# A change to a kernel

A Trainium2 kernel in Tile. Each change is traced through the code before it is run; then its result is given, and at the end why.

## The reference

~~~python
import numpy as np
import jax
import jax.numpy as jnp
def _softmax(x, axis=-1):
    return jax.nn.softmax(x, axis=axis)
def _gelu(x):
    return jax.nn.gelu(x, approximate=True)
def _silu(x):
    return jax.nn.silu(x)
def _sigmoid(x):
    return jax.nn.sigmoid(x)
def _layernorm(x, axis=-1, eps=1e-05):
    m = jnp.mean(x, axis=axis, keepdims=True)
    v = jnp.var(x, axis=axis, keepdims=True)
    return (x - m) / jnp.sqrt(v + eps)
def _scatter_add(tgt, idx, src, axis=0):
    return tgt.at[idx].add(src)
def _segment_sum(src, seg, n):
    return jax.ops.segment_sum(src, seg, n)
kernel_name = 'mk_gnn_preln_d1_gnn_r8_98e71b'
def setup_inputs(seed: int=0):
    np.random.seed(seed)
    _w = jnp.asarray
    def _rec_inputs():
        import jax
        import jax.numpy as jnp
        _gk = jax.random.key(seed)
        x = -0.0005121 + 1.001 * jax.random.normal(jax.random.fold_in(_gk, 1), (12500, 64), jnp.float32)
        _s = jax.random.randint(jax.random.fold_in(_gk, 2), (100000,), 0, 12500, jnp.int32)
        _d = jax.random.randint(jax.random.fold_in(_gk, 3), (100000,), 0, 12500, jnp.int32)
        _loop = jnp.arange(12500, dtype=jnp.int32)
        src = jnp.concatenate([_s, _d, _loop])
        dst = jnp.concatenate([_d, _s, _loop])
        _o = jnp.argsort(dst, stable=True)
        src = src[_o]
        dst = dst[_o]
        edge_weight1 = jax.random.uniform(jax.random.fold_in(_gk, 12), (212500, 1), jnp.float32, 0.0, 0.999999)
        return (x, src, dst, edge_weight1)
    x, src, dst, edge_weight1 = _rec_inputs()
    def _L0_gnn_setup():
        import jax, jax.numpy as jnp
        import numpy as np
        N_NODES = 6250
        N_EDGES = 100000
        NODE_NF = 64
        HIDDEN_NF = 128
        def _linear_params(key, fan_in, fan_out):
            kw, kb = jax.random.split(key)
            bound = 1.0 / np.sqrt(fan_in)
            W = jax.random.uniform(kw, (fan_in, fan_out), minval=-bound, maxval=bound, dtype=jnp.float32)
            b = jax.random.uniform(kb, (fan_out,), minval=-bound, maxval=bound, dtype=jnp.float32)
            return (W, b)
        key = jax.random.key(seed)
        ks = jax.random.split(key, 8)
        h = jax.random.normal(ks[0], (N_NODES, NODE_NF), dtype=jnp.float32)
        row = jax.random.randint(ks[1], (N_EDGES,), 0, N_NODES)
        col = jax.random.randint(ks[2], (N_EDGES,), 0, N_NODES)
        dist = jax.random.uniform(ks[3], (N_EDGES, 1), dtype=jnp.float32)
        eW1, eb1 = _linear_params(ks[4], 2 * NODE_NF + 1, HIDDEN_NF)
        eW2, eb2 = _linear_params(ks[5], HIDDEN_NF, HIDDEN_NF)
        nW1, nb1 = _linear_params(ks[6], HIDDEN_NF + NODE_NF, HIDDEN_NF)
        nW2, nb2 = _linear_params(ks[7], HIDDEN_NF, NODE_NF)
        return {'h': h, 'row': row, 'col': col, 'dist': dist, 'eW1': eW1, 'eb1': eb1, 'eW2': eW2, 'eb2': eb2, 'nW1': nW1, 'nb1': nb1, 'nW2': nW2, 'nb2': nb2}
    _L0_gnn_all = _L0_gnn_setup()
    _L0_gnn_in = {k: v for k, v in _L0_gnn_all.items() if k in ('eW1', 'eb1', 'eW2', 'eb2', 'nW1', 'nb1', 'nW2', 'nb2')}
    del _L0_gnn_all
    return {'x': x, 'src': src, 'dst': dst, 'edge_weight1': edge_weight1, 'L0_gnn_eW1': _L0_gnn_in['eW1'], 'L0_gnn_eb1': _L0_gnn_in['eb1'], 'L0_gnn_eW2': _L0_gnn_in['eW2'], 'L0_gnn_eb2': _L0_gnn_in['eb2'], 'L0_gnn_nW1': _L0_gnn_in['nW1'], 'L0_gnn_nb1': _L0_gnn_in['nb1'], 'L0_gnn_nW2': _L0_gnn_in['nW2'], 'L0_gnn_nb2': _L0_gnn_in['nb2']}
def reference(x, src, dst, edge_weight1, L0_gnn_eW1, L0_gnn_eb1, L0_gnn_eW2, L0_gnn_eb2, L0_gnn_nW1, L0_gnn_nb1, L0_gnn_nW2, L0_gnn_nb2):
    import jax
    import jax.numpy as jnp
    def _L0_gnn_ref(h, row, col, dist, eW1, eb1, eW2, eb2, nW1, nb1, nW2, nb2):
        import jax, jax.numpy as jnp
        import numpy as np
        N_NODES = 6250
        N_EDGES = 100000
        NODE_NF = 64
        HIDDEN_NF = 128
        def _linear_params(key, fan_in, fan_out):
            kw, kb = jax.random.split(key)
            bound = 1.0 / np.sqrt(fan_in)
            W = jax.random.uniform(kw, (fan_in, fan_out), minval=-bound, maxval=bound, dtype=jnp.float32)
            b = jax.random.uniform(kb, (fan_out,), minval=-bound, maxval=bound, dtype=jnp.float32)
            return (W, b)
        edge_in = jnp.concatenate([h[row], h[col], dist], axis=1)
        e = jax.nn.silu(edge_in @ eW1 + eb1)
        e = jax.nn.silu(e @ eW2 + eb2)
        agg = jax.ops.segment_sum(e, row, num_segments=h.shape[0])
        node_in = jnp.concatenate([h, agg], axis=1)
        out = jax.nn.silu(node_in @ nW1 + nb1) @ nW2 + nb2
        return out
    h = jnp.maximum(_layernorm(x, axis=-1), 0.0)
    x = x + _L0_gnn_ref(h, src, dst, edge_weight1, L0_gnn_eW1, L0_gnn_eb1, L0_gnn_eW2, L0_gnn_eb2, L0_gnn_nW1, L0_gnn_nb1, L0_gnn_nW2, L0_gnn_nb2)
    return x
_drawn_inputs = setup_inputs
def setup_inputs(seed=0):
    import zlib
    import numpy as np
    out = dict(_drawn_inputs(seed))
    spreads = {}
    factors = {'edge_weight1': 43.543, 'L0_gnn_eb1': 2.706, 'L0_gnn_nb1': 4.602}
    for name, (base, spread) in spreads.items():
        noise = np.random.default_rng([zlib.crc32(name.encode()), seed]).standard_normal(out[name].shape)
        drawn = base * np.exp(spread * noise) if base else spread * noise
        out[name] = jnp.asarray(drawn.astype(out[name].dtype))
    for name, factor in factors.items():
        out[name] = (out[name] * factor).astype(out[name].dtype)
    return out
~~~

## The kernel

This version passes the check below. Parts that the changes do not touch are left out, as marked.

~~~python
import itertools
from contextlib import ExitStack
import concourse.bass as bass
import concourse.tile as tile
from concourse import mybir
from concourse._compat import with_exitstack
from concourse.masks import make_identity
F32 = mybir.dt.float32
F32R = mybir.dt.float32r
F16 = mybir.dt.float16
BF16 = mybir.dt.bfloat16
I32 = mybir.dt.int32
AF = mybir.ActivationFunctionType
OP = mybir.AluOpType
# ... lines 15 to 17 left out
P = 128
L = 125
WL = 60
STEP = 25
SPAN = 3 * STEP + WL
FEW = 12
HB = 64
BLK = 1024
HALF = BLK // 2
TB = BLK // P
PAIR = 2 * BLK
G = 4
W = 144
# ... lines 31 to 33 left out
ENDS = [P * sum(n for n, _, _ in LEVELS[: w + 1]) for w in range(len(LEVELS))]
SURE = [end - spare for end, (_, _, spare) in zip(ENDS, LEVELS)]
ROWS = ENDS[-1]
CAP = ROWS // P
FIRST = 4
ZP, ZB = 96, 5
# ... lines 40 to 43 left out
def rows_of(ap, parts):
    return bass.AP(tensor=ap.tensor, offset=ap.offset, ap=[[0, parts], [1, ap.shape[-1]]])
def halves(ap):
    return ap.bitcast(F32R)
@with_exitstack
def tile_gnn(ctx: ExitStack, tc: tile.TileContext, x, src, dst, ew, eW1, eb1, eW2, eb2, nW1, nb1, nW2, nb2, out):
    nc = tc.nc
    N, D = x.shape
    H = eW2.shape[0]
    E = src.shape[0]
    assert D == 64 and H == P and N % L == 0
    NB = N // L
    assert NB % G == 0 and NB <= P
    NP = -(-E // PAIR)
# ... lines 58 to 63 stand in the diff
    zeros = const.tile([ZP, P * G * W // ZP], F32, name="zeros")
    nc.gpsimd.memset(zeros, 0.0)
    quads = q[: NB * ROWS, :].rearrange("(b s) w -> b (s w)", s=G * ROWS)
    fills = [
        (w, B, r)
        for w, (_, _, spare) in enumerate(LEVELS)
# ... lines 70 to 74 left out
    def fill(w, B, r):
        part = quads[B : B + ZB, r * G * W : min(r + P, ENDS[w]) * G * W].rearrange("b (r n) -> r b n", r=ZP)
        i = nc.scalar.dma_start(part, zeros[:, None, : part.shape[-1]].to_broadcast(list(part.shape))).ins
        for group in ("rows", "loads"):
            tc.declare_no_dep(i, group=group, reason="rows of ranks that lie before the empty slots")
        tc.add_to_no_dep_group(f"fills{w}", i)
        filled[w].append(i.name)
    def rows16(dma, to, of):
# ... lines 83 to 89 stand in the diff
    fp1 = feeding.enter_context(tc.tile_pool(name="fp1", bufs=1, side="right"))
    lp = listing.enter_context(tc.tile_pool(name="lists", bufs=1, side="right"))
    xss = [fp1.tile([P, CH, D], F32, name=f"xs{i}") for i in range(3)]
    x0 = lp.tile([P, NE, D], F32, name="x0")
# ... lines 94 to 154 stand in the diff
    w1n = const.tile([P, H], F32, name="w1n")
# ... lines 156 to 161 stand in the diff
    nc.vector.tensor_scalar(plus, part, HB - 0.5, None, op0=OP.is_gt)
    nc.vector.scalar_tensor_tensor(same, plus, -float(HB), part, op0=OP.mult, op1=OP.add)
    row = const.tile([P, 2], F32, name="row")
    nc.vector.tensor_copy(row[:, 0:1], same)
    nc.vector.tensor_scalar(row[:, 1:2], plus, float(STEP), None, op0=OP.mult)
    nc.vector.tensor_scalar(plus, same, float(WL + 2), None, op0=OP.is_equal)
# ... lines 168 to 174 stand in the diff
    nc.vector.tensor_scalar(since, diff, 0.5, float(G), op0=OP.is_lt, op1=OP.mult)
    earlier = const.tile([P, TB, TB], BF16, name="earlier")
# ... lines 177 to 186 stand in the diff
    rowsD = const.tile([P, NT, 2, HALF], BF16, name="rowsD")
    tb0 = dram.tile([P * NE, 2 * H], F32, name="tb0")
    tb00 = dram.tile([P * G, 2 * H], F32, name="tb00")
    ta_buckets, tb_buckets = (t.rearrange("(l b) f -> l b f", b=NB) for t in (ta, tb))
    def product(s, hr, ps, tag, to):
        abs_ = []
        for a in range(2):
# ... lines 194 to 216 stand in the diff
            for g in range(2):
                nc.gpsimd.dma_start(win[at : at + 3, g, a], three2)
    for xs in xss:
        nc.gpsimd.memset(xs, 0.0)
    w2 = const.tile([P, H], F32, name="w2")
    w1g = const.tile([P, H], F32, name="w1g")
    w2n = const.tile([P, D], F32, name="w2n")
    nb1c = const.tile([P, 1], F32, name="nb1c")
    nb2b = const.tile([P, D], F32, name="nb2b")
# ... lines 226 to 232 left out
        nc.gpsimd.dma_start(nb1c, bass.AP(tensor=nb1.tensor, offset=nb1.offset, ap=[[1, P], [1, 1]]))
# ... lines 234 to 245 left out
    def nodes(B, xr, zo, ps, sb, tag, bank=None, then=()):
# ... lines 247 to 263 left out
        os_ = sb.tile([L, G, D], F32, name="os")
        nc.vector.tensor_tensor(os_, o, xr, op=OP.add)
        for more in then:
            nc.vector.tensor_copy(bank, more())
        yield
        rows16(nc.sync.dma_start, out_rows[:, b : b + G, :], os_)
    NQ, NA, NO = 4, 3, 5
    ld = ctx.enter_context(tc.tile_pool(name="ld", bufs=3))
    wk = ctx.enter_context(tc.tile_pool(name="wk", bufs=2))
# ... lines 273 to 287 stand in the diff
        nc.tensor.matmul(misc, before, none[:, 0:1].to_broadcast([P, G * P]), start=True, stop=True)
        nc.vector.tensor_scalar(numbers, nodes1[:, :NB], -1.0, None, op0=OP.add)
        nc.vector.tensor_copy(spots, nodes1)
        zone = const.tile([P, NB], F32, name="zone")
        nc.vector.tensor_scalar(zone, nodes1[:, :NB], -(0.5 + G / 2), 1.0 / G, op0=OP.add, op1=OP.mult)
# ... lines 293 to 322 stand in the diff
                table, end = (tb0, NE * P) if s < EARLY else (tb, NB * P)
                if s < 2 * FIRST_PAIRS:
                    table, end = tb00, G * P
                assert s < EARLY or len(done_b) == NB // G
                if g == 0:
                    of = identb[:, p % HB :: HB][:, :, None].to_broadcast([P, 2, HB])
                    nc.scalar.copy(sels[p % NW].rearrange("p (a m) -> p a m", a=2), of)
                    at = nc.sync.value_load(base_i[:, p : p + 1], min_val=0, max_val=end - SPAN)
                    for a in range(2):
                        rows = table[bass.ds(at, SPAN), :]
                        of = [[2 * H, WL], [4 * STEP * H, 2], [1, 2 * H]]
# ... lines 334 to 340 stand in the diff
            for _ in before_count.pop(s, ()):
                pass
            win, pick = blk[s]
            p, g = s // 2, s % 2
            def picked():
                bc = lists.pop(s)
                nc.vector.scalar_tensor_tensor(halves(pick), bc, same, extras[p % 2][:, g], op0=OP.is_equal, op1=OP.add)
            n = min(BLK, E - s * BLK)
            mine = bkt[:, g * TB : (g + 1) * TB, p]
# ... lines 350 to 354 left out
            for k, m, at in shape:
                if k * m:
                    nc.vector.tensor_tensor(
                        oh[:k, at : at + m],
                        numbers[:k, None, :].to_broadcast([k, m, NB]),
                        mine[:k, at : at + m, None].to_broadcast([k, m, NB]),
                        op=OP.is_equal,
                    )
            each = wk.tile([P, NB], BF16, name="each")
            with nc.allow_low_precision("whole numbers up to eight"):
                nc.vector.tensor_reduce(each, oh.rearrange("p t b -> p b t"), AX.X, OP.add)
            spread(s)
            yield
            if s:
# ... lines 369 to 376 stand in the diff
            nc.vector.tensor_tensor(
                alike, mine[:, :, None].to_broadcast(wide), mine[:, None, :].to_broadcast(wide), op=OP.is_equal
            )
            nc.vector.tensor_tensor(terms[:, :, NB:], alike, earlier, op=OP.mult)
            yield
            nc.vector.tensor_tensor(terms[:, :, :NB], oh, upto[:, None, :].to_broadcast([P, TB, NB]), op=OP.mult)
            rank = wk.tile([P, TB], F32, name="rank")
            nc.vector.tensor_reduce(rank, terms, AX.X, OP.add)
# ... lines 385 to 392 stand in the diff
            limits = [(SURE[w] + 0.1, OP.is_gt) for w in ready_at if s + 1 == ready_at[w]]
            closed = s + 1 == nblocks or needed[s + 1] != needed[s]
            if closed:
                limits.append((SURE[needed[s]] - 0.1, OP.is_lt))
            if s + 1 == nblocks:
                limits.append((ROWS + 0.1, OP.is_gt))
            for limit, op in limits:
                u = wk.tile([1, NB + 1], F32, name="u")
                nc.vector.tensor_tensor(u[:, :NB], upto[:1], zone[:1], op=OP.subtract)
# ... lines 402 to 414 left out
        def send(s):
            p, g = s // 2, s % 2
            win, pick = blk.pop(s)
# ... lines 418 to 420 left out
            to = ranked.pop(s)
            places = locE[:, g * TB : (g + 1) * TB, p].rearrange("p (a i t) -> p i t a", a=2, i=2)
            for i in range(2):
# ... lines 424 to 440 left out
                for ts, k in same:
                    at = places[:, i, ts, :k]
                    nc.scalar.copy(qs[:, ts, :k, H:], at[:, :, :, None].to_broadcast(list(at.shape) + [W - H]))
                for a in range(2):
                    for t in range(2 * i, 2 * i + 2):
# ... lines 446 to 460 left out
                            for zeroed in filled[w] if s >= ready_at[w] else []:
                                tc.add_manual_dep(ins, zeroed, AFTER)
                        tc.add_to_no_dep_group("rows", ins)
                        tc.add_to_no_dep_group(f"rows{needed[s]}", ins)
                        last_rows[s] = ins
                yield
        last_rows = {}
        def send_all(s0, s1):
            for s in range(s0, s1):
                load(s + 2)
# ... lines 471 to 477 stand in the diff
                    pending[needed[s]] -= j == PIECES - 1
                    yield
                if s + 1 == nblocks:
                    pending[needed[s]] -= 1
                    yield
        batches = [(w, B, n) for w, (n, _, _) in enumerate(LEVELS) for B in range(NB // G)]
        steps = [(w, B, n, g) for w, B, n in batches for g in range(n)]
        PIECES = 1 + TB // G
        pending = [needed.count(w) for w in range(len(LEVELS))]
# ... lines 487 to 489 left out
        def fetch(i):
# ... lines 491 to 494 left out
            at = B * G * ROWS + G * (ENDS[c] - n * P)
# ... lines 496 to 516 left out
        def of(k):
# ... lines 518 to 529 left out
        def s_pt(k):
# ... lines 531 to 537 left out
            for b, same in itertools.groupby(range(G), lambda t: tiles[t][1]):
                same = list(same)
                cols = slice(same[0], same[-1] + 1)
                for i in range(2):
                    nc.tensor.matmul(
# ... lines 543 to 547 left out
                        skip_group_check=True,
# ... lines 549 to 593 left out
        def s_add(k):
# ... lines 595 to 603 left out
            if c == len(LEVELS) - 1:
# ... lines 605 to 607 left out
                tails.append(nodes(B, *node_in[B], mm, ndp[1], "mm", bank, then))
        tails, node_in = [], {}
        turn = [
            (s_pt, 1), (s_add, -2), None, (s_bias, 1), (s_p2, 0), (s_one, 3), None, (s_turn, 2), (s_one_t, 2), None, (s_seg, -1), None,
        ]
        hooks = sum(1 for s in turn if s is None)
        def norm(xs, n):
            xs = xs[:, :n, :]
            wide = [P, n, D]
# ... lines 617 to 623 stand in the diff
            var = fp.tile([P, NE], F32, name="var")[:, :n]
            nc.vector.tensor_reduce(var, xs, AX.X, OP.add)
            nc.vector.tensor_scalar(var, var, 1.0 / D, EPS, op0=OP.mult, op1=OP.add)
            nc.scalar.activation(var, var, AF.Sqrt)
            yield
            nc.vector.reciprocal(var, var)
            nc.vector.scalar_tensor_tensor(xs, cen, 0.0, var[:, :, None].to_broadcast(wide), op0=OP.max, op1=OP.mult)
            yield
        def turned(xs, g):
            ht = mm.tile([P, G // 2, P], F32, name="ht", tag="mm")
            for i in range(G // 2):
                nc.tensor.transpose(
                    ht[:, i, :], xs[:, g + 2 * i : g + 2 * i + 2, :].rearrange("p j d -> p (j d)"), ident
                )
            hr = fp.tile([P, G // 2, P], F32, name="hr")
            nc.scalar.copy(hr, ht)
            return hr
        def first_rows(g):
# ... lines 642 to 648 stand in the diff
            for to in ([tb00.rearrange("(p j) f -> p j f", j=G)] if g == 0 else []) + [rows]:
                nc.sync.dma_start(to, got.rearrange("p g k h -> p g (k h)"))
            yield
        def loaded(b0, n, xs):
            for part_ in (slice(0, 112), slice(112, L)):
                nc.sync.dma_start(xs[part_, :n, :], x_rows[part_, b0 : b0 + n, :])
            yield
        def normed(b0, n, xs):
            yield from norm(xs, n)
            yield
            ready.add(b0)
        def products(b0, g, xs):
            assert b0 in ready
            b = b0 + g
# ... lines 663 to 669 stand in the diff
                half = slice(a * D, (a + 1) * D)
                nc.tensor.matmul(zo[a], w1n[half, :], hr[half, :, :L], start=True, stop=True)
            for a in range(2):
                nc.scalar.copy(zos.rearrange("p (i a l) -> p i a l", a=2, l=L)[:, :, a], zo[a])
            yield
            nc.sync.dma_start(own[:, b // G, :], zos)
# ... lines 676 to 682 stand in the diff
            yield
        def turns(todo, width):
            todo, doing = [x if type(x) is tuple else (None, x) for x in todo], []
            while todo or doing:
                if todo and len(doing) < width and (todo[0][0] is None or todo[0][0] in ready):
                    doing.append(todo.pop(0)[1])
                for d in list(doing):
                    if next(d, 0) == 0:
# ... lines 691 to 699 stand in the diff
            )
            nc.vector.tensor_scalar(
# ... lines 702 to 727 stand in the diff
            yield
            nc.vector.tensor_scalar(t[:, of], sf[:, of], 0.5 - NB / 2, 1.0 / NB, op0=OP.add, op1=OP.mult)
            nc.vector.tensor_scalar(t[:, of], t[:, of], float(3 * 2**22), None, op0=OP.add)
            nc.vector.tensor_scalar(t[:, of], t[:, of], -float(3 * 2**22), None, op0=OP.add)
# ... lines 732 to 749 stand in the diff
            fv, low = f.rearrange("p t g e -> p (t g) e"), lo.rearrange("p t g -> p (t g)")
            for i, (op, sign, limit) in enumerate(((OP.max, 1.0, WL - 0.5), (OP.min, -1.0, 0.5))):
                for j in range(2 * NT):
                    nc.vector.tensor_reduce(ends[:, i, j : j + 1], fv[:, j : j + 1, :], AX.X, op)
                    yield
                nc.vector.tensor_tensor(ends[:, i, :], ends[:, i, :], low, op=OP.subtract)
                nc.vector.tensor_scalar(ends[:, i, :], ends[:, i, :], sign, limit, op0=OP.mult, op1=OP.is_gt)
                yield
            nc.vector.tensor_reduce(bad[:, 0:1], ends.rearrange("p i g -> p (i g)"), AX.X, OP.max)
            yield
        def groups():
            starts = list(range(0, NB, CH))
            size = lambda b0: min(CH, NB - b0)
            of = [(b0, size(b0), xss[i % len(xss)]) for i, b0 in enumerate(starts)]
            todo = [loaded(*of[0]), loaded(*of[1]), normed(*of[0])]
            for i, b0 in enumerate(starts):
                if i + 2 < len(starts):
                    todo.append((b0, loaded(*of[i + 2])))
                todo += [(b0, products(b0, g, of[i][2])) for g in range(0, size(b0), G)]
                if i + 1 < len(starts):
                    todo.insert(len(todo) - size(b0) // G + 1, normed(*of[i + 1]))
            return todo
# ... lines 772 to 812 stand in the diff
        lda = work.enter_context(tc.tile_pool(name="lda", bufs=NA))
        ones_ = work.enter_context(tc.tile_pool(name="ones", bufs=NO))
        ndp = []
        pieces = send_all(2 * FIRST, nblocks)
        LEAD = 3 * PIECES
        total = PIECES * (nblocks - 2 * FIRST)
        goal_of = lambda w: min(PIECES * (LEVELS[w][1] - 2 * FIRST) + LEAD, total)
# ... lines 820 to 828 left out
        first = -3
# ... lines 830 to 838 left out
        at = 0
        ending = [(s_add, -2), (s_seg, -1), None, None, (s_add, -1), None, None]
        for k in range(first, len(steps) + 1):
            for s in turn if k < len(steps) else ending:
                if s is None:
                    w, _, n, g = steps[min(max(k, 0), len(steps) - 1)]
# ... lines 845 to 873 left out
    with tc.If(flag > 0):
        general_sums(tc, N, E, NB, H, src, dst, ew, ta, tb, aggT, eW1[2 * D : 2 * D + 1, :], eb1, w2, ident, ones, eb2r, part)
        with tc.tile_pool(name="fin", bufs=2) as fin, tc.tile_pool(name="fps", bufs=4, space=PSUM) as fps:
# ... lines 877 to 879 left out
def general_sums(tc, N, E, NB, H, src, dst, ew, ta, tb, aggT, w1d_row, eb1, w2, ident, ones, eb2r, part):
# ... lines 881 to 883 left out
    with ExitStack() as ctx:
        gd = ctx.enter_context(tc.tile_pool(name="gd", bufs=1, space=DRAM))
        gc = ctx.enter_context(tc.tile_pool(name="gc", bufs=1))
        gw = ctx.enter_context(tc.tile_pool(name="gw", bufs=1))
# ... lines 888 to 900 left out
        before = gc.tile([P, P], F32, name="before")
        nc.vector.tensor_scalar(before, diff, 0.0, None, op0=OP.is_lt)
        spare = gc.tile([P, 1], F32, name="spare")
        nc.vector.tensor_scalar(spare, part, float(N), None, op0=OP.add)
        def tile_of(at, n):
# ... lines 906 to 915 left out
            for k, (idx, table) in enumerate(((si, ta[:]), (di, tb[:]))):
                got = gw.tile([P, 2 * H], F32, name=f"got{k}")
# ... lines 918 to 925 left out
            sf = gw.tile([P, 1], F32, name="gsf")
# ... lines 927 to 935 left out
            to = gw.tile([P, 1], F32, name="gto")
# ... lines 937 to 951 left out
            add = gw.tile([P, H], F32, name="gadd")
# ... lines 953 to 994 left out
~~~

## The check

Each version is built for the chip and then run in the instruction-level simulator with its race detector on. The run must end, and the outputs must be finite and agree with the reference within bounds. A version can fail by a data race, a semaphore race, a deadlock, NaN or inf, wrong values, a read of memory that it has not written, or a refusal by the build. The simulator fills memory that was never written with NaN and refuses most reads of bytes that still belong to an earlier tile. Tile gives a tile its slot at its first write; tiles of one tag take their slots in the order in which the code first writes them, while other ready work may be reordered; a deadlock over slots is found when the kernel is built.

## Change 1, to the kernel above

~~~diff
--- before.py
+++ after.py
@@ -58,6 +58,12 @@
     LAST = E - (NP - 1) * PAIR
     PAD = PAIR - LAST
     assert LEVELS[-1][1] == -(-E // BLK) and PAD < BLK and PAD % FEW == 0 and (-PAD) % HALF >= FEW
+    work = ExitStack()
+    work.enter_context(
+        tc.manual_schedule(
+            engines={mybir.EngineType.PE, mybir.EngineType.DVE, mybir.EngineType.Activation, mybir.EngineType.SP}
+        )
+    )
     const = ctx.enter_context(tc.tile_pool(name="const", bufs=1))
     dram = ctx.enter_context(tc.tile_pool(name="dram", bufs=1, space=DRAM))
     q = dram.tile([(NB * CAP + 1) * P, W], F32, name="q")
@@ -83,7 +89,7 @@
         for part in (slice(0, 112), slice(112, L)):
             dma(to[part], of[part])
     CH = 12
-    NE, EARLY, FIRST_PAIRS = 16, 30, 2
+    NE, EARLY, FIRST_PAIRS = 16, 30, 3
     x_rows = x.rearrange("(l b) d -> l b d", b=NB)
     feeding, listing = ExitStack(), ExitStack()
     fp = feeding.enter_context(tc.tile_pool(name="fp", bufs=3, side="right"))
@@ -94,61 +100,16 @@
     srcR = lp.tile([NP, PAIR], I32, name="srcR")
     NT = -(-NP // HB)
     dstR = lp.tile([P, NT, 2, HALF], I32, name="dstR")
-    firstR = lp.tile([P, NT], I32, name="firstR")
     sf, t = (lp.tile([NP, PAIR], F32, name=n) for n in ("sf", "t"))
     f = lp.tile([P, NT, 2, HALF], F32, name="f")
     lo = lp.tile([P, NT, 2], F32, name="lo")
     ewR, ewH = (lp.tile([NP, PAIR], F32, name=n) for n in ("ewR", "ewH"))
-    nc.vector.memset(srcR[96:NP, LAST:], N)
-    nc.vector.memset(ewR[96:NP, LAST:], 0.0)
-    nc.vector.memset(firstR, 0)
-    for a in range(2):
-        nc.vector.memset(dstR[a * HB + HB // 2 : (a + 1) * HB, NT - 1], (2 + a) * STEP)
-    ones = const.tile([1, P], F32, name="ones")
-    nc.vector.memset(ones, 1.0)
-    warm = const.tile([1, 1], F32, name="warm")
-    nc.scalar.activation(warm, ones[:, 0:1], AF.Sqrt)
-    for j0, j1 in ((0, G), (G, NE)):
-        nc.sync.dma_start(x0[:, j0:j1], x[j0 * P : j1 * P, :].rearrange("(p j) d -> p j d", j=j1 - j0))
-    vec = lambda v, lo_, n, m: bass.AP(tensor=v.tensor, offset=v.offset + lo_, ap=[[m, n], [1, m]])
-    three = lp.tile([3, H], F32, name="three")
-    three2 = lp.tile([3, 2, H], F32, name="three2")
-    nc.scalar.dma_start(three[0:2, :], rows_of(eW1[2 * D : 2 * D + 1, :], 2))
-    nc.scalar.dma_start(three[2:3, :], rows_of(eb1, 1))
-    for to, v, queue in ((srcR, src, nc.sync), (ewR, ew, nc.scalar)):
-        for p0, p1 in ((0, 96), (96, NP - 1)):
-            queue.dma_start(to[p0:p1, :], vec(v, p0 * PAIR, p1 - p0, PAIR))
-        queue.dma_start(to[NP - 1 : NP, :LAST], vec(v, (NP - 1) * PAIR, 1, LAST))
-    shown = lambda p0, n, lo_, dims: bass.AP(tensor=dst.tensor, offset=dst.offset + p0 * PAIR + lo_, ap=[[PAIR, n]] + dims)
-    MORE = LAST - BLK - HALF
-    for T in range(NT):
-        for a in range(2):
-            whole = min(HB, NP - T * HB) - (a == 1 and T == NT - 1)
-            for n0, n1 in ((0, HB // 2), (HB // 2, HB)):
-                n1 = min(n1, whole)
-                of = shown(T * HB + n0, n1 - n0, a * HALF, [[BLK, 2], [1, HALF]])
-                nc.sync.dma_start(dstR[a * HB + n0 : a * HB + n1, T], of)
-            n = min(HB, NP - T * HB)
-            nc.scalar.dma_start(firstR[a * HB : a * HB + n, T : T + 1], shown(T * HB, n, 0, [[1, 1]]))
-    at = HB + NP - 1 - (NT - 1) * HB
-    nc.sync.dma_start(dstR[at : at + 1, NT - 1, 0], shown(NP - 1, 1, HALF, [[1, HALF]]))
-    nc.sync.dma_start(dstR[at : at + 1, NT - 1, 1, :MORE], shown(NP - 1, 1, BLK + HALF, [[1, MORE]]))
-    last = bass.AP(tensor=dst.tensor, offset=dst.offset + E - FEW, ap=[[PAD, 1], [0, PAD // FEW], [1, FEW]])
-    nc.scalar.dma_start(dstR[at : at + 1, NT - 1, 1, MORE:].rearrange("p (r e) -> p r e", e=FEW), last)
     ident = const.tile([P, P], F32, name="ident")
     make_identity(nc, ident)
-    identb = const.tile([P, P], BF16, name="identb")
-    nc.vector.tensor_copy(identb, ident)
     part_i = const.tile([P, 1], I32, name="part_i")
     nc.gpsimd.iota(part_i, pattern=[[0, 1]], base=0, channel_multiplier=1)
-    part = const.tile([P, 1], F32, name="part")
-    nc.vector.tensor_copy(part, part_i)
-    part1 = const.tile([P, 1], F32, name="part1")
-    nc.vector.tensor_scalar(part1, part, 1.0, None, op0=OP.add)
     nodes_i = const.tile([P, L], I32, name="nodes_i")
     nc.gpsimd.iota(nodes_i, pattern=[[1, L]], base=1, channel_multiplier=0)
-    nodes1 = const.tile([P, L], F32, name="nodes1")
-    nc.vector.tensor_copy(nodes1, nodes_i)
     diff = const.tile([P, P], I32, name="diff")
     nc.gpsimd.iota(diff, pattern=[[1, P]], base=0, channel_multiplier=-1)
     w1 = const.tile([P, 2, H], F32, name="w1")
@@ -156,6 +117,60 @@
     for a in range(2):
         half = slice(a * D, (a + 1) * D)
         nc.gpsimd.dma_start(w1[half, :, :], eW1[: 2 * D, :].rearrange("(s k) f -> k s f", s=2))
+    NW = 3
+    wins = [const.tile([P, 2, 2, 2, H], F32, name=f"win{i}") for i in range(NW)]
+    sels = [const.tile([P, P], BF16, name=f"sel{i}") for i in range(NW)]
+    nc.gpsimd.memset(wins[0], 0.0)
+    nc.gpsimd.memset(srcR[96:NP, LAST:], N)
+    nc.gpsimd.memset(ewR[96:NP, LAST:], 0.0)
+    for a in range(2):
+        for g in range(2):
+            nc.gpsimd.memset(dstR[a * HB + HB // 2 : (a + 1) * HB, NT - 1, g], (a + 2 * g) * STEP)
+    for win in wins[1:]:
+        nc.gpsimd.memset(win, 0.0)
+    vec = lambda v, lo_, n, m: bass.AP(tensor=v.tensor, offset=v.offset + lo_, ap=[[PAIR, n], [1, m]])
+    MORE = LAST - BLK - HALF
+    def load_x0(j0, j1):
+        nc.sync.dma_start(x0[:, j0:j1], x[j0 * P : j1 * P, :].rearrange("(p j) d -> p j d", j=j1 - j0))
+    def load_sources(h):
+        at = h * BLK
+        for p0, p1, n in ((0, 96, BLK), (96, NP - 1, BLK), (NP - 1, NP, min(BLK, LAST - at))):
+            nc.sync.dma_start(srcR[p0:p1, at : at + n], vec(src, p0 * PAIR + at, p1 - p0, n))
+    def load_weights():
+        for p0, p1, n in ((0, 96, PAIR), (96, NP - 1, PAIR), (NP - 1, NP, LAST)):
+            nc.sync.dma_start(ewR[p0:p1, :n], vec(ew, p0 * PAIR, p1 - p0, n))
+    def load_destinations(T):
+        n, end = min(HB, NP - T * HB), T == NT - 1
+        for a in range(2):
+            for g in range(2):
+                at = g * BLK + a * HALF
+                whole = n - (end and a == 1 and g == 1)
+                nc.sync.dma_start(dstR[a * HB : a * HB + whole, T, g], vec(dst, T * HB * PAIR + at, whole, HALF))
+        if end:
+            at = HB + n - 1
+            nc.sync.dma_start(dstR[at : at + 1, T, 1, :MORE], vec(dst, (NP - 1) * PAIR + BLK + HALF, 1, MORE))
+            last = bass.AP(tensor=dst.tensor, offset=dst.offset + E - FEW, ap=[[PAD, 1], [0, PAD // FEW], [1, FEW]])
+            nc.sync.dma_start(dstR[at : at + 1, T, 1, MORE:].rearrange("p (r e) -> p r e", e=FEW), last)
+    three = lp.tile([3, H], F32, name="three")
+    three2 = lp.tile([3, 2, H], F32, name="three2")
+    ew0 = lp.tile([2 * 2, HALF], F32, name="ew0")
+    ew0s = [lp.tile([2 * 2, HALF], F32, name=f"ew0{i}") for i in range(2)]
+    nc.scalar.dma_start(three[0:2, :], rows_of(eW1[2 * D : 2 * D + 1, :], 2))
+    nc.scalar.dma_start(three[2:3, :], rows_of(eb1, 1))
+    nc.scalar.dma_start(ew0, bass.AP(tensor=ew.tensor, offset=ew.offset, ap=[[HALF, 4], [1, HALF]]))
+    load_x0(0, G)
+    load_destinations(0)
+    load_sources(0)
+    ones = const.tile([1, P], F32, name="ones")
+    nc.vector.memset(ones, 1.0)
+    warm = const.tile([1, 1], F32, name="warm")
+    nc.scalar.activation(warm, ones[:, 0:1], AF.Sqrt)
+    none = const.tile([P, NB], BF16, name="none")
+    nc.vector.memset(none, 0.0)
+    bad = const.tile([P, 2], F32, name="bad")
+    nc.vector.memset(bad, 0.0)
+    part = const.tile([P, 1], F32, name="part")
+    nc.vector.tensor_copy(part, part_i)
     flag_i = const.tile([1, 1], I32, name="flag_i")
     same = const.tile([P, 1], F32, name="same")
     plus = const.tile([P, 1], F32, name="plus")
@@ -168,7 +183,19 @@
     nc.vector.scalar_tensor_tensor(same, plus, -1e6, same, op0=OP.mult, op1=OP.add)
     extras = [const.tile([P, 2, HALF], F32, name=f"extra{i}") for i in range(2)]
     for extra in extras:
-        nc.vector.tensor_copy(extra, plus[:, :, None].to_broadcast([P, 2, HALF]))
+        nc.scalar.copy(extra, plus[:, :, None].to_broadcast([P, 2, HALF]))
+    twice = lp.tile([P, P], F32, name="twice")
+    nc.vector.tensor_copy(
+        twice.rearrange("k (a m) -> k a m", a=2), ident[:, None, :HB].to_broadcast([P, 2, HB])
+    )
+    nodes1 = const.tile([P, L], F32, name="nodes1")
+    nc.vector.tensor_copy(nodes1, nodes_i)
+    identb = const.tile([P, P], BF16, name="identb")
+    nc.vector.tensor_copy(identb, ident)
+    less = const.tile([P, P], F32, name="less")
+    nc.vector.tensor_scalar(halves(less), ident, -1.0, None, op0=OP.mult)
+    part1 = const.tile([P, 1], F32, name="part1")
+    nc.vector.tensor_scalar(part1, part, 1.0, None, op0=OP.add)
     before = const.tile([P, P], BF16, name="before")
     nc.vector.tensor_scalar(before, diff, 0.5, float(G), op0=OP.is_gt, op1=OP.mult)
     since = const.tile([P, P], BF16, name="since")
@@ -177,10 +204,6 @@
     nc.vector.memset(earlier, 0.0)
     for j in range(1, TB):
         nc.vector.memset(earlier[:, j, :j], float(G))
-    none = const.tile([P, NB], BF16, name="none")
-    nc.vector.memset(none, 0.0)
-    bad = const.tile([P, 2], F32, name="bad")
-    nc.vector.memset(bad, 0.0)
     ta = dram.tile([P * NB, 2 * H], F32, name="ta")
     tb = dram.tile([P * NB, 2 * H], F32, name="tb")
     ews = dram.tile([2, NP, 2, 2, HALF], F32, name="ews")
@@ -194,23 +217,23 @@
             half = slice(a * D, (a + 1) * D)
             ab = ps.tile([P, G // 2, H], F32, name="ab", tag=tag)
             for i in range(G // 2):
-                nc.tensor.matmul(ab[:, i], hr[half, i, :], w1[half, s, :], start=True, stop=True)
+                nc.tensor.matmul(
+                    ab[:, i], hr[half, i, :], w1[half, s, :], start=i == 0, stop=False, skip_group_check=True
+                )
             abs_.append(ab)
         to = to.rearrange("l (i a) k h -> l a k i h", a=2)
         for a in range(2):
             nc.scalar.copy(halves(to[:, a, 0]), abs_[a])
-        yield
         for a in range(2):
-            nc.vector.tensor_tensor(to[:, a, 1], abs_[a], to[:, a, 0], op=OP.subtract)
+            nc.tensor.matmul(
+                abs_[a], halves(less), halves(to[:, a, 0]), start=False, stop=True, skip_group_check=True
+            )
+        for a in range(2):
+            nc.scalar.copy(halves(to[:, a, 1]), abs_[a])
     own = dram.tile([P, NB // G, G * L], F32, name="own")
     bkt = const.tile([P, 2 * TB, NP], BF16, name="bkt")
     locE = const.tile([P, 2 * TB, NP], BF16, name="locE")
     base_i = const.tile([1, NT * HB], I32, name="base_i")
-    NW = 3
-    wins = [const.tile([P, 2, 2, 2, H], F32, name=f"win{i}") for i in range(NW)]
-    sels = [const.tile([P, P], BF16, name=f"sel{i}") for i in range(NW)]
-    for win in wins:
-        nc.vector.memset(win, 0.0)
     def last_rows_of(win):
         for a in range(2):
             at = a * HB + WL
@@ -273,15 +296,10 @@
     cnt = ctx.enter_context(tc.tile_pool(name="cnt", bufs=1))
     qsp = ctx.enter_context(tc.tile_pool(name="qs", bufs=8))
     top = ctx.enter_context(tc.tile_pool(name="to", bufs=6))
-    with ExitStack() as work:
+    with work:
         mm = work.enter_context(tc.tile_pool(name="mm", bufs=4, space=PSUM))
         p2p = work.enter_context(tc.tile_pool(name="p2", bufs=2, space=PSUM))
         sgp = work.enter_context(tc.tile_pool(name="sg", bufs=1, space=PSUM))
-        work.enter_context(
-            tc.manual_schedule(
-                engines={mybir.EngineType.PE, mybir.EngineType.DVE, mybir.EngineType.Activation, mybir.EngineType.SP}
-            )
-        )
         misc = sgp.tile([P, G * P], F32, name="misc")
         upto, numbers, spots = misc[:, :NB], misc[:, NB : 2 * NB], misc[:, 2 * NB : 2 * NB + L]
         bank = misc[:, : G * L]
@@ -293,30 +311,23 @@
         nc.vector.tensor_scalar(zone, zone, float(3 * 2**22), None, op0=OP.add)
         nc.vector.tensor_scalar(zone, zone, -float(3 * 2**22), None, op0=OP.add)
         nc.vector.scalar_tensor_tensor(zone, zone, float(ROWS * G - G), numbers, op0=OP.mult, op1=OP.add)
-        nc.vector.tensor_copy(upto, zone)
         blk, lists, ranked, summed = {}, {}, {}, {}
         nblocks = -(-E // BLK)
         needed = [min(w for w, (_, end, _) in enumerate(LEVELS) if s < end) for s in range(nblocks)]
         def load_rows(s):
             if s < nblocks:
                 p, g = s // 2, s % 2
-                if s == 0:
-                    for i, v in enumerate((ewH, ewR)):
-                        for a in range(2):
-                            at = a * HB + WL + i
-                            of = v[0:1].rearrange("p (g a e) -> p g a e", g=2, a=2)[:, :, a]
-                            nc.sync.dma_start(extras[0][at : at + 1], of)
-                elif g == 0:
+                if g == 0:
                     for a in range(2):
                         at = a * HB + WL
-                        nc.sync.dma_start(extras[p % 2][at : at + 2], ews[:, p, :, a])
+                        if not (p == 1): nc.sync.dma_start(extras[p % 2][at : at + 2], ews[:, p, :, a])
         def spread(s):
             if s < nblocks:
                 p, g = s // 2, s % 2
                 bc = mm.tile([P, HALF], F32, name="bc", tag="mm")
                 nc.tensor.matmul(bc, sels[p % NW], rowsD[:, p // HB, g], start=True, stop=True)
                 lists[s] = bc
-        def load(s):
+        def load(s, rows=True):
             if s < nblocks:
                 p, g = s // 2, s % 2
                 win = wins[p % NW]
@@ -334,7 +345,8 @@
                         of = bass.AP(tensor=rows.tensor, offset=rows.offset + 2 * a * STEP * H, ap=of)
                         nc.sync.dma_start(win[a * HB : a * HB + WL, :, a].rearrange("p g k h -> p g (k h)"), of)
                 blk[s] = [win[:, g], ld.tile([P, HALF], F32, name="pick")]
-            load_rows(s + 1)
+            if rows:
+                load_rows(s + 1)
         def count(s):
             if s >= nblocks:
                 return
@@ -369,8 +381,7 @@
                 counted(s - 1)
             nc.tensor.matmul(upto, before, each, start=False, stop=True, skip_group_check=True)
             summed[s] = each
-            if s:
-                picked()
+            picked()
             terms = cnt.tile([P, TB, NB + TB], F32, name="terms")
             alike = cnt.tile([P, TB, TB], BF16, name="alike")
             wide = [P, TB, TB]
@@ -385,8 +396,6 @@
             to = top.tile([P, TB], I32, name="to")
             nc.vector.tensor_scalar(to[:, : -(-n // P)], rank[:, : -(-n // P)], float(NB * ROWS), None, op0=OP.min)
             ranked[s] = to
-            if not s:
-                picked()
             yield
         def counted(s):
             nc.tensor.matmul(upto, since, summed.pop(s), start=False, stop=True, skip_group_check=True)
@@ -471,7 +480,10 @@
                 i, rest = divmod(s - FILL0, FILL_EACH)
                 if rest == 0 and 0 <= i < len(fills):
                     fill(*fills[i])
-                for j, _ in enumerate(itertools.zip_longest(send(s), count(s + 1))):
+                if s == 0:
+                    for _ in send(s):
+                        pass
+                for j, _ in enumerate(itertools.zip_longest(send(s) if s else (), count(s + 1))):
                     if s + 1 == nblocks and j == 1:
                         counted(s)
                         flagged()
@@ -617,7 +629,7 @@
             mean = fp.tile([P, NE], F32, name="mean")[:, :n]
             nc.vector.tensor_reduce(mean, xs, AX.X, OP.add)
             nc.vector.tensor_scalar(mean, mean, 1.0 / D, None, op0=OP.mult)
-            cen = fp1.tile([P, NE, D], F32, name="cen")[:, :n]
+            cen = fp1.tile([P, CH, D], F32, name="cen")[:, :n]
             nc.vector.tensor_tensor(cen, xs, mean[:, :, None].to_broadcast(wide), op=OP.subtract)
             nc.scalar.activation(xs, cen, AF.Square)
             yield
@@ -642,7 +654,7 @@
             hr = turned(x0, g)
             yield
             got = fp.tile([P, G, 2, H], F32, name="got", tag="rows")
-            yield from product(1, hr, mm, "mm", got)
+            product(1, hr, mm, "mm", got)
             yield
             j0, j1 = (0, G) if g == 0 else (G, NE)
             rows = tb0[j0 * P : j1 * P, :].rearrange("(p j) f -> p j f", j=j1 - j0)[:, g - j0 : g - j0 + G, :]
@@ -663,7 +675,7 @@
             hr = turned(xs, g)
             yield
             rows_a = fp.tile([P, G, 2, H], F32, name="rows_a", tag="rows")
-            yield from product(0, hr, mm, "mm", rows_a)
+            product(0, hr, mm, "mm", rows_a)
             zos = fp1.tile([P, G * L], F32, name=f"zos{b // G % 2}")
             zo = [mm.tile([P, G // 2, L], F32, name="zo", tag="mm") for _ in range(2)]
             for a in range(2):
@@ -676,7 +688,7 @@
             nc.sync.dma_start(ta_buckets[:, b : b + G, :], rows_a.rearrange("p g k h -> p g (k h)"))
             done_a.append(b // G)
             got = fp.tile([P, G, 2, H], F32, name="got", tag="rows")
-            yield from product(1, hr, mm, "mm", got)
+            product(1, hr, mm, "mm", got)
             yield
             nc.sync.dma_start(tb_buckets[:, b : b + G, :], got.rearrange("p g k h -> p g (k h)"))
             done_b.append(b // G)
@@ -691,9 +703,9 @@
                         doing.remove(d)
                     else:
                         yield
-        def destinations():
-            lim = lp.tile([P, NT], F32, name="lim")
-            more = lp.tile([P, 1], F32, name="more")
+        lim = lp.tile([P, NT], F32, name="lim")
+        more = lp.tile([P, 1], F32, name="more")
+        def limits():
             nc.vector.memset(lim, float(NB * P - SPAN))
             nc.vector.tensor_scalar(
                 lim[:, 0:1], row[:, 0:1], EARLY / 2 - 0.5, float((NB - NE) * P), op0=OP.is_gt, op1=OP.mult
@@ -702,26 +714,25 @@
                 more, row[:, 0:1], FIRST_PAIRS - 0.5, float((NE - G) * P), op0=OP.is_gt, op1=OP.mult
             )
             nc.vector.scalar_tensor_tensor(lim[:, 0:1], lim[:, 0:1], float(G * P - SPAN), more, op0=OP.add, op1=OP.add)
-            yield
-            nc.scalar.copy(f[:, 0], dstR[:, 0])
-            yield
-            base = lp.tile([P, NT], F32, name="base")
-            nc.vector.tensor_copy(base, firstR)
-            nc.vector.tensor_tensor(base, base, lim, op=OP.min)
-            lot = mm.tile([1, NT, P], F32, name="lot", tag="mm")
-            for T in range(NT):
-                nc.tensor.transpose(lot[:, T, :], base[:, T : T + 1], ident)
-            nc.vector.tensor_scalar(lo[:, :, 0], base, row[:, 1:2], None, op0=OP.add)
-            nc.vector.tensor_scalar(lo[:, :, 1], lo[:, :, 0], float(2 * STEP), None, op0=OP.add)
-            yield
-            nc.scalar.copy(base_i.rearrange("p (t r) -> p t r", r=HB), lot[:, :, :HB])
-            for T in range(NT):
-                if T:
-                    nc.scalar.copy(f[:, T], dstR[:, T])
-                nc.vector.tensor_tensor(
-                    rowsD[:, T], f[:, T], lo[:, T, :, None].to_broadcast([P, 2, HALF]), op=OP.subtract
-                )
-                yield
+        def destinations(T):
+            firstf = fp.tile([P, 1], F32, name="firstf")
+            nc.scalar.copy(firstf, dstR[:, T, 0, 0:1])
+            first = mm.tile([P, 1], F32, name="first", tag="mm")
+            nc.tensor.matmul(first, twice, firstf, start=True, stop=True)
+            yield
+            base = fp.tile([P, 1], F32, name="base")
+            nc.vector.tensor_tensor(base, first, lim[:, T : T + 1], op=OP.min)
+            lot = mm.tile([1, P], F32, name="lot", tag="mm")
+            nc.tensor.transpose(lot, base, ident)
+            nc.vector.tensor_scalar(lo[:, T, 0:1], base, row[:, 1:2], None, op0=OP.add)
+            nc.vector.tensor_scalar(lo[:, T, 1:2], lo[:, T, 0:1], float(2 * STEP), None, op0=OP.add)
+            yield
+            nc.scalar.copy(base_i[:, T * HB : (T + 1) * HB], lot[:, :HB])
+            yield
+            nc.scalar.copy(f[:, T], dstR[:, T])
+            yield
+            nc.vector.tensor_tensor(rowsD[:, T], f[:, T], lo[:, T, :, None].to_broadcast([P, 2, HALF]), op=OP.subtract)
+            yield
         def sources(h):
             of = slice(h * BLK, (h + 1) * BLK)
             nc.scalar.copy(sf[:, of], srcR[:, of])
@@ -732,18 +743,25 @@
             yield
             nc.vector.scalar_tensor_tensor(sf[:, of], t[:, of], -float(NB), sf[:, of], op0=OP.mult, op1=OP.add)
             yield
-            for v, to in ((sf, bkt), (t, locE)):
+            for v, to in ((t, locE), (sf, bkt)):
                 for k0 in range(h * TB, (h + 1) * TB, 4):
                     tr = mm.tile([P, 4, NP], F32, name="tr", tag="mm")
                     for k in range(4):
                         nc.tensor.transpose(tr[:, k, :], v[:, (k0 + k) * P : (k0 + k + 1) * P], ident[:NP, :NP])
                     nc.scalar.add(to[:, k0 : k0 + 4, :], tr, 1.0 if to is locE else 0.0)
                     yield
+        def first_weights():
+            nc.scalar.copy(halves(ew0s[0]), ew0)
+            yield
+            nc.vector.tensor_tensor(ew0s[1], ew0, ew0s[0], op=OP.subtract)
+            for i in range(2):
+                nc.scalar.dma_start(ews[i, 0].rearrange("g a e -> (g a) e"), ew0s[i])
+            yield
         def edge_weights():
-            nc.scalar.copy(halves(ewH), ewR)
-            nc.gpsimd.tensor_tensor(ewR, ewR, ewH, op=OP.subtract)
+            nc.vector.tensor_tensor(ewR, ewR, ewH, op=OP.subtract)
             for i, v in enumerate((ewH, ewR)):
-                nc.gpsimd.dma_start(ews[i], v.rearrange("p (g a e) -> p g a e", g=2, a=2))
+                nc.scalar.dma_start(ews[i, 1:], v[1:].rearrange("p (g a e) -> p g a e", g=2, a=2))
+            load_rows(2)
             yield
         def checks():
             ends = lp.tile([P, 2, 2 * NT], F32, name="ends")
@@ -772,41 +790,47 @@
         done_a, done_b, ready = [], [], set()
         with listing:
             todo = groups()
-            lists_, rows_, src0, src1, weights = destinations(), norm(x0, NE), sources(0), sources(1), edge_weights()
+            lists_, rows_, src0, src1 = destinations(0), norm(x0[:, :G], G), sources(0), sources(1)
             made = [first_rows(g) for g in range(0, NE, G)]
-            before_count = {1: src1}
-            count0 = count(0)
-            next(lists_)
-            next(rows_)
-            next(src0)
+            before_count = {1: src1, 2: edge_weights()}
+            firstw = first_weights()
             nc.vector.tensor_copy(halves(three2[:, 0, :]), three)
             nc.vector.tensor_tensor(three2[:, 1, :], three, three2[:, 0, :], op=OP.subtract)
             last_rows_of(wins[0])
-            order = [rows_, rows_, made[0], src0, made[0], src0, weights, lists_, made[0], made[0], src0, src0, lists_]
-            order += [lists_, src0, src0]
+            limits()
+            order = [rows_, lists_, rows_, firstw, lists_, src0, rows_, made[0], src0, firstw, lists_, made[0], src0]
+            order += [lists_, made[0], lists_]
             for part_ in order:
                 next(part_)
+            nc.vector.tensor_copy(upto, zone)
             load(0)
             load_rows(0)
-            for part_ in (count0, lists_, src1, count0):
-                next(part_)
+            load(1, rows=False)
+            load_sources(1)
+            load_weights()
+            for _ in src0:
+                pass
+            for _ in count(0):
+                pass
+            load_destinations(1)
+            load_x0(G, NE)
+            for _ in range(2):
+                list(todo.pop(0))
             for win in wins[1:]:
                 last_rows_of(win)
             later_weights()
+            rest = turns(todo, 3)
+            feed = itertools.chain(norm(x0[:, G:], NE - G), turns(made[1:], 2), destinations(1))
+            feed = itertools.chain(feed, itertools.islice(rest, 40), checks(), rest)
+            for i, _ in enumerate(send_all(0, 2 * FIRST)):
+                if i == 0:
+                    nc.scalar.copy(halves(ewH), ewR)
+                for _ in range(0 if i < PIECES else 2 if i < 2 * PIECES else 4):
+                    next(feed, None)
             for _ in range(2):
                 p2 = p2p.tile([P, G, H], F32, name="p2")
                 nc.tensor.matmul(p2, ones, b2f[0:1], start=True, stop=True)
                 nc.scalar.copy(b2f, p2)
-            for _ in count0:
-                pass
-            for _ in range(2):
-                list(todo.pop(0))
-            load(1)
-            rest = turns(todo, 3)
-            feed = itertools.chain(turns(made[1:], 2), itertools.islice(rest, 40), checks(), rest)
-            for i, _ in enumerate(send_all(0, 2 * FIRST)):
-                for _ in range(2 if i < PIECES else 4):
-                    next(feed, None)
         aggp = ctx.enter_context(tc.tile_pool(name="aggp", bufs=1))
         aggT = aggp.tile([P, NB, L], F32, name="aggT")
         ld2 = work.enter_context(tc.tile_pool(name="ld2", bufs=NQ))
~~~

### Trace

1. The hunks in order.
- `work` and `manual_schedule` move to the top, so PE, DVE, Activation and SP follow program order from there.
- `FIRST_PAIRS` goes from 2 to 3.
- `firstR` goes. The loads become helpers (`load_x0`, `load_sources`, `load_weights`, `load_destinations`), and `wins`/`sels` move up. `ew0` and `ew0s` are new.
- `extras` are filled on ScalarE. `twice` and `less` are new.
- `product` is now a plain function that subtracts through the PE in PSUM.
- `load_rows` loses its `s == 0` branch and gains `if not (p == 1)`. `load` gains `rows`.
- `count` always calls `picked()` early. `send_all` runs `send(0)` alone.
- `cen` shrinks to `CH`. `destinations` takes `T`, and `limits` is separate.
- `first_weights` writes `ews[i, 0]`; `edge_weights` writes `ews[i, 1:]` and calls `load_rows(2)`. The prologue order is rewritten.

2. Sizes. E = 212500 gives NP = 104, NT = 2, LAST = 1556, PAD = 492, MORE = 20. `srcR[96:104, 1556:]` is memset, and the last row is loaded with 1024 elements and then min(1024, 532) = 532. That fills 1556 exactly. For `dstR`, T = 1 has n = 40. The four memsets cover the upper 32 rows of each half, and the short last row gets 20 elements plus 492 repeated ones, which make 512. Every byte is written before `scalar.copy(f[:, T], ...)`.

3. `product`. The first matmul of each `ab` has `start=i == 0`. By the Trainium skill's PSUM page this clears the bits of the whole bank. The i = 1 matmul therefore overwrites its clear columns, and the `less` matmul adds the negative of the rounded copy. The two `ab` tiles are separate slots, 1 KiB of data each, so neither start disturbs the other. `less` is the negated identity, written before the prologue runs. The residue is right.

4. Trip counts of the prologue. `lists_` appears five times in `order`, and `destinations(0)` has five yields, the last after `rowsD[:, 0]`. `rows_` appears three times for norm's three visible yields. `made[0]` appears three times, and its third step stores to `tb00`. `firstw` appears twice, so `ews[i, 0]` is issued before `load_rows(0)`. `cen` with CH = 12 holds NE - G = 12. These counts agree.

5. `FIRST_PAIRS = 3`: pairs 0 to 2 read `tb00`, which has 512 rows, with base at most 512 - 135 = 377. At about 17 edges a node, pair 2 begins near node 241. `load(6)` needs `tb0`; it comes at s = 4, after roughly 30 feed steps. The norm and the three remaining `first_rows` take about a dozen, so the table has been written by then.

6. The weight rows of `extras`: who writes them for each pair? Pair 0: `load_rows(0)` reads `ews[:, 0]`, written by `first_weights`. Pair 1: `load(1, rows=False)` skips it, leaving `load_rows(2)` inside `edge_weights`. There s = 2 gives p = 1, and `if not (p == 1)` suppresses both DMAs. `extras[1]` rows 60, 61, 124 and 125 keep the broadcast of `plus`, which is 1 only where `same` equals WL + 2, hence 0 there.

7. Consequence of step 6. `pick` for blocks 2 and 3 adds 0 instead of the edge weights. The distance term vanishes for 2048 edges, whose weights reach 43.5 and multiply a row of `eW1` bounded by 0.088. Many source nodes would get a wrong aggregate. The values are finite, and no later line reloads pair 1.

8. Pair 2: is `ews[:, 2]` written before it is read? `send_all` begins each trip with `load(s + 2)` and only afterwards runs `count(s + 1)`.
- s = 0: `load(2)` calls `load_rows(3)`; g = 1, so nothing is issued. Then `count(1)` consumes `src1`.
- s = 1: `load(3)` calls `load_rows(4)`; p = 2, g = 0, so `nc.sync.dma_start(extras[0][at : at + 2], ews[:, 2, :, a])` is issued for both a.
- Still in s = 1, `count(2)` pops `edge_weights()`, whose body runs only now and issues `nc.scalar.dma_start(ews[i, 1:], ...)`.
The read stands earlier in program order than the only write of those bytes.

9. Could another writer close this? `first_weights` writes `ews[i, 0]` only. The generator stored in `before_count` is lazy, and no other printed line advances it. Dependencies follow traced order, so the Activation-queue write waits for the SP read rather than the reverse. The read therefore meets DRAM that was never written. These bytes are meant for `extras[0]` rows 60, 61, 124 and 125, and for `pick` of blocks 4 and 5.

10. `ewH`: its copy comes at i == 0, after `send(0)` and the first step of `count(1)`. `edge_weights` reads it at s = 1, so that order is sound. `ewR` was loaded by `load_weights()` before. Starting the stores at partition 1 with `v[1:]` is done by DMA.

11. `picked()` for block 0 now precedes the rank work. It needs `bc`, `same` and `extras[0]`; `load_rows(0)` was issued before `count(0)`, and the tracked dependency covers it. `upto` is seeded after the `misc` matmul and before `count(0)`; matmuls with `start=False` add where the earlier one set the bits.

12. Ranking. Two faults are certain: pair 1's weights are never loaded (finite and wrong), and pair 2's weights are read from `ews` before `edge_weights` stores them. The second is a read of unwritten memory, met during the run before any output comparison. It should surface as an uninitialised read, with NaN as its alternative face. If that read were somehow satisfied, wrong values would remain.

Verdict before the run: it reads memory that it has not written, or goes out of bounds (chance of passing: 3 in 100).

### Result

The version produced NaN or inf.

~~~text
NonfiniteError: ews_181 has 2048 nan elements, 100%
~~~

## Trying a fix

Steps 8 and 9 found it: the 2048 NaN elements, 100%, of `ews_181` are one `ews[:, 2, :, a]`, 2 × 2 × 512, read before `edge_weights()`. The stores must follow the `ewH` copy and precede `load(3)`. Step 6's guard also needs removal.

~~~diff
--- before.py
+++ after.py
@@ -321,5 +321,5 @@
                     for a in range(2):
                         at = a * HB + WL
-                        if not (p == 1): nc.sync.dma_start(extras[p % 2][at : at + 2], ews[:, p, :, a])
+                        nc.sync.dma_start(extras[p % 2][at : at + 2], ews[:, p, :, a])
         def spread(s):
             if s < nblocks:
@@ -793,5 +793,5 @@
             lists_, rows_, src0, src1 = destinations(0), norm(x0[:, :G], G), sources(0), sources(1)
             made = [first_rows(g) for g in range(0, NE, G)]
-            before_count = {1: src1, 2: edge_weights()}
+            before_count = {1: src1}
             firstw = first_weights()
             nc.vector.tensor_copy(halves(three2[:, 0, :]), three)
@@ -826,4 +826,6 @@
                 if i == 0:
                     nc.scalar.copy(halves(ewH), ewR)
+                elif i == 1:
+                    next(edge_weights())
                 for _ in range(0 if i < PIECES else 2 if i < 2 * PIECES else 4):
                     next(feed, None)
~~~

At i == 1 the first trip is still open, since `count(1)` yields three times. `ewH` is copied, the stores of pairs 1 onward are traced, and only then does `load(3)` read pair 2. `load_rows(2)` now fills `extras[1]` before `count(2)`. No new tile or slot is needed, and every dependency points forward. The remaining risk is a later fault in the rewritten prologue that the NaN stop hid; it looks smaller than the evidence for this order. Chance of passing: 85 in 100.

The patched version passed the check.

The run confirms the two mends together; neither was tested alone, and the patched version was not run on a chip. The patch cures both faults. It gives up the late place of `edge_weights()`, just before `count(2)`. "The stores must follow the `ewH` copy and precede `load(3)`" is too strong: they must precede `load_rows(4)`, which could have been moved behind them instead.

## Why change 1 failed

The rule is that a read must follow its write in traced order. It comes from the code and from Tile's dependency tracking: a write that is traced later waits for the read.

Before the change, `weights` stood in `order` ahead of `load(0)`, so the stores to `ews` were traced before any load from it. A chip would be harmed too: the load would take whatever DRAM held as edge weights (not run).

The trace in hindsight. The verdict before the run was right in its cause; step 8 decided it, by placing `load_rows(4)` before `count(2)` pops `edge_weights()`. Step 12 said it "should surface as an uninitialised read"; the message is a NonfiniteError, the NaN that the same step gave second. The 30 feed steps before `load(6)` recount correctly.

The second fault, pair 1 suppressed by `if not (p == 1)`, is real in the code, but the first run stopped before any comparison could show it. The patched version has neither the guard nor the early read. Its pass also supports steps 3 and 5 in the simulator.

To carry over. When a change defers a store into a lazily run generator, find the trip that first advances it, and check every prefetch issued earlier in that trip or before for reads of the stored bytes.
